# A change to a kernel

A Trainium2 kernel in Tile. Each change is traced through the code before it is run; then its result is given, and at the end why.

## The inputs

From the reference program:

~~~python
kernel_name = 'mk_seq_preln_d1_jaxref_r4_4589a2'
~~~

The reference program's inputs, by name, type and shape:

~~~text
L0_attn_hidden_states: float32 [4, 512, 512]
L0_attn_Wq: float32 [512, 1024]
L0_attn_Wk: float32 [512, 1024]
L0_attn_Wv: float32 [512, 2048]
L0_attn_Wg: float32 [512, 2048]
L0_attn_Ws: float32 [512, 1024]
L0_attn_Wo: float32 [2048, 512]
L0_attn_g_norm_weight: float32 [128]
L0_ffn_gate_w: float32 [512, 1536]
L0_ffn_up_w: float32 [512, 1536]
L0_ffn_down_w: float32 [1536, 512]
L0_ffn_gate_scale: float32 [1536]
L0_ffn_up_scale: float32 [1536]
L0_ffn_down_scale: float32 [512]
~~~

## The kernel

This version passes the check below.

~~~python
from contextlib import ExitStack
import concourse.bass as bass
import concourse.tile as tile
from concourse import mybir
from concourse._compat import with_exitstack
from concourse.masks import make_identity
F32 = mybir.dt.float32
F32R = mybir.dt.float32r
I32 = mybir.dt.int32
AF = mybir.ActivationFunctionType
ALU = mybir.AluOpType
AX = mybir.AxisListType
P = 128
EPS = 1e-5
@with_exitstack
def kernel_body(
    ctx: ExitStack,
    tc: tile.TileContext,
    x: bass.AP,
    Wq: bass.AP,
    Wk: bass.AP,
    Wv: bass.AP,
    Wg: bass.AP,
    Ws: bass.AP,
    Wo: bass.AP,
    g_norm: bass.AP,
    gate_w: bass.AP,
    up_w: bass.AP,
    down_w: bass.AP,
    gate_scale: bass.AP,
    up_scale: bass.AP,
    down_scale: bass.AP,
    out: bass.AP,
):
    nc = tc.nc
    B, T, D = x.shape
    DK = M = 64
    DV = 128
    H = Wq.shape[1] // DK
    FF = gate_w.shape[1]
    NT = T // P
    KC = D // P
    HG = 2
    NG = H // HG
    HM = HG * M
    HV = HG * DV
    TH = T // 2
    NH = NT * HG
    NFC = FF // P
    QSCALE = DK ** -0.5
    const = ctx.enter_context(tc.tile_pool(name="const", bufs=1))
    resid = ctx.enter_context(tc.tile_pool(name="resid", bufs=1))
    xpool = ctx.enter_context(tc.tile_pool(name="xpool", bufs=2))
    one = ctx.enter_context(tc.tile_pool(name="one", bufs=1))
    two = ctx.enter_context(tc.tile_pool(name="two", bufs=2))
    dram = ctx.enter_context(tc.tile_pool(name="dram", bufs=1, space=bass.MemoryType.DRAM))
    ps1 = ctx.enter_context(tc.tile_pool(name="ps1", bufs=1, space=bass.MemoryType.PSUM))
    ps2 = ctx.enter_context(tc.tile_pool(name="ps2", bufs=2, space=bass.MemoryType.PSUM))
    ps3 = ctx.enter_context(tc.tile_pool(name="ps3", bufs=3, space=bass.MemoryType.PSUM))
    turn = [0]
    def bank(name, n=None):
        if n is None:
            n = turn[0]
            turn[0] = (n + 1) % 3
        return ps1.tile([P, 512], F32, tag=f"bank{n}", name=name)
    ident = const.tile([P, P], F32, tag="ident", name="ident")
    make_identity(nc, ident)
    tri = const.tile([P, P], F32, tag="tri", name="tri")
    nc.gpsimd.memset(tri, 1.0)
    nc.gpsimd.affine_select(
        out=tri,
        in_=tri,
        compare_op=ALU.is_ge,
        fill=0.0,
        base=0,
        pattern=[[1, P]],
        channel_multiplier=-1,
    )
    mhalf = const.tile([P, NH], F32, tag="mhalf", name="mhalf")
    nc.gpsimd.memset(mhalf, -0.5)
    dsc = const.tile([P, D], F32, tag="dsc", name="dsc")
    NS = 2 * NFC + 1
    srow = const.tile([NS, P], F32, tag="srow", name="srow")
    scol = const.tile([P, NS], F32, tag="scol", name="scol")
    gwh = const.tile([P, 1], F32, tag="gwh", name="gwh")
    def load_scales():
        nc.gpsimd.dma_start(dsc, down_scale.partition_broadcast(P))
        nc.gpsimd.dma_start(srow[0:NFC, :], gate_scale.rearrange("(c p) -> c p", p=P))
        nc.gpsimd.dma_start(srow[NFC : 2 * NFC, :], up_scale.rearrange("(c p) -> c p", p=P))
        nc.gpsimd.dma_start(srow[2 * NFC : NS, :], g_norm.rearrange("(c p) -> c p", p=P))
    def scale_columns():
        pt = bank("ps_scol")
        nc.tensor.transpose(pt[:, :NS], srow, ident[:NS, :NS])
        nc.vector.tensor_copy(scol, pt[:, :NS])
        nc.vector.tensor_scalar_mul(gwh, scol[:, 2 * NFC : NS], 0.5)
    DELTA = 2.0 ** -12
    UNDER = 1.0 - 2.0 ** -13
    MATRICES = {"s": (Ws, HM), "k": (Wk, HM), "q": (Wq, HM), "v": (Wv, 2 * HV), "g": (Wg, HV)}
    wt = {}
    split = {}
    wo = {}
    work = []
    def other():
        if work:
            work.pop(0)[1]()
    def need(key):
        while any(name == key for name, _ in work):
            other()
    RAW = 1024
    raw, to_fetch = [], []
    for g in range(NG):
        names = [nm for nm in MATRICES if nm != "v" or g % 2 == 1 or g == 0]
        for nm in names:
            n = g if nm != "v" else 0 if g == 0 else (g + 1) // 2
            if nm != "v" or n < NG // 2:
                parts = max(1, KC * MATRICES[nm][1] // RAW)
                to_fetch += [(nm, n, part, KC // parts) for part in range(parts)]
    fetched = [0]
    def fetch():
        if to_fetch:
            nm, g, part, chunks = to_fetch.pop(0)
            src, width = MATRICES[nm]
            tag = f"raw{fetched[0] % 2}"
            fetched[0] += 1
            w = one.tile([P, RAW], F32, tag=tag, name=f"raw_{nm}_{g}_{part}")[:, : chunks * width]
            rows = src[part * chunks * P : (part + 1) * chunks * P, g * width : (g + 1) * width]
            nc.sync.dma_start(
                w.rearrange("p (c n) -> p c n", c=chunks), rows.rearrange("(c p) n -> p c n", p=P)
            )
            raw.append(w)
    def load_matrix(nm, g, first):
        width = MATRICES[nm][1]
        w = one.tile([P, 3, KC * width], F32R, tag=f"w_{nm}", name=f"w_{nm}_{g}")
        wt[nm] = w
        if not first:
            nc.sync.dma_start(w.bitcast(F32), split[nm, g])
            return
        scale = QSCALE if nm == "q" else 1.0
        pieces = KC * width // 512
        def source(n):
            per = min(pieces, RAW // 512)
            return raw[n // per - done[0]][:, n % per * 512 : (n % per + 1) * 512]
        done = [0]
        def high(n):
            nc.scalar.mul(w[:, 0, n * 512 : (n + 1) * 512], source(n), UNDER * scale)
        def rest(n):
            cols = slice(n * 512, (n + 1) * 512)
            hi, lo = w[:, 0, cols].bitcast(F32), w[:, 1, cols].bitcast(F32)
            if scale == 1.0:
                nc.vector.tensor_tensor(w[:, 1, cols], source(n), hi, ALU.subtract)
            else:
                nc.vector.scalar_tensor_tensor(
                    w[:, 1, cols], source(n), scale, hi, ALU.mult, ALU.subtract
                )
            nc.vector.scalar_tensor_tensor(w[:, 2, cols], hi, DELTA, lo, ALU.mult, ALU.subtract)
            if (n + 1) * 512 % RAW == 0 or n + 1 == pieces:
                raw.pop(0)
                done[0] += 1
                fetch()
            if n + 1 == pieces:
                split[nm, g] = dram.tile(
                    [P, 3, KC * width], F32, tag=f"split_{nm}_{g}", name=f"split_{nm}_{g}"
                )
                nc.sync.dma_start(split[nm, g], w.bitcast(F32))
        def step(n):
            if n + 1 < pieces:
                high(n + 1)
            rest(n)
        work.append((nm, lambda: high(0)))
        work.extend((nm, lambda n=n: step(n)) for n in range(pieces))
    def load_wo(g):
        wo[g] = one.tile([P, HG, D], F32, tag="w_o", name=f"w_o_{g}")
        nc.sync.dma_start(wo[g], Wo[g * HV : (g + 1) * HV, :].rearrange("(c p) n -> p c n", p=P))
    x1 = [resid.tile([P, NT, D], F32, tag=f"x1_{b}", name=f"x1_{b}") for b in range(B)]
    xs = {}
    def layernorm(b, which, n_bank=None):
        src = x1[b]
        dst = [
            xpool.tile([P, KC, T], F32R, tag=f"xs{i}", name=f"xs{which}_{b}_{i}")
            for i in range(4 - which)
        ]
        xs[b] = dst
        stats = two.tile([P, NT, 6], F32, tag="stats", name=f"stats{which}_{b}")
        mv = two.tile([P, NT, 2], F32, tag="mv", name=f"mv{which}_{b}")
        rstd = two.tile([P, NT], F32, tag="rstd", name=f"rstd{which}_{b}")
        xn, pts = {}, {}
        def measure(n):
            nc.vector.bn_stats(stats[:, n, :], src[:, n, :])
            nc.vector.bn_aggr(mv[:, n, :], stats[:, n, :])
            nc.vector.tensor_scalar_add(rstd[:, n : n + 1], mv[:, n, 1:2], EPS)
            nc.gpsimd.tensor_tensor(rstd[:, n : n + 1], rstd[:, n : n + 1], mhalf[:, n : n + 1], ALU.pow)
        def normalise(n):
            xn[n] = two.tile([P, D], F32, tag="xn", name=f"xn{which}_{b}_{n}")
            nc.vector.tensor_scalar(
                xn[n], src[:, n, :], mv[:, n, 0:1], rstd[:, n : n + 1], ALU.subtract, ALU.mult
            )
        def transposes(n):
            pt = bank(f"ps_xn{which}_{b}_{n}", n_bank).rearrange("p (c t) -> p c t", c=KC)
            for c in range(KC):
                nc.tensor.transpose(pt[:, c, :], xn[n][:, c * P : (c + 1) * P], ident)
            hi = dst[0][:, :, n * P : (n + 1) * P]
            if which == 1:
                nc.scalar.mul(hi, pt, UNDER)
            else:
                nc.scalar.copy(hi, pt)
            pts[n] = pt
        def parts(n):
            cols = slice(n * P, (n + 1) * P)
            hi, lo = dst[0][:, :, cols].bitcast(F32), dst[1][:, :, cols]
            nc.vector.tensor_tensor(lo, pts[n], hi, ALU.subtract)
            if which == 1:
                nc.vector.scalar_tensor_tensor(
                    dst[2][:, :, cols], lo.bitcast(F32), -1.0 / DELTA, hi, ALU.mult, ALU.add
                )
                nc.scalar.mul(lo, lo.bitcast(F32), 1.0 / DELTA)
        steps = [lambda n=n: measure(n) for n in range(NT)]
        steps.insert(2, lambda: normalise(0))
        steps.insert(4, lambda: normalise(1))
        for n in range(NT):
            steps.append(lambda n=n: transposes(n))
            if n + 2 < NT:
                steps.append(lambda n=n: normalise(n + 2))
            steps.append(lambda n=n: parts(n))
        return steps
    steps = []
    def next_steps(count=1):
        for _ in range(min(count, len(steps))):
            steps.pop(0)()
    QMAX = 464.0
    BIG = 3.0e38
    rounded = [
        dram.tile([P, 3, D], F32, tag=f"rounded_{c}", name=f"rounded_{c}") for c in range(NFC)
    ]
    to_round = [(c, m) for c in range(NFC) for m in range(3)]
    staged = []
    def stage():
        if to_round:
            c, m = to_round.pop(0)
            cols = slice(c * P, (c + 1) * P)
            w = one.tile([P, D], F32, tag="raw0", name=f"qw_{c}_{m}")
            if m < 2:
                src = (gate_w, up_w)[m][:, cols].rearrange("(c p) n -> p c n", p=P)
                nc.sync.dma_start(w.rearrange("p (c n) -> p c n", n=P), src)
            else:
                nc.sync.dma_start(w, down_w[cols, :])
            staged.append((c, m, w))
    def quantize():
        got = {}
        def first():
            c, m, w = got["w"] = staged.pop(0)
            at = one.tile([P, 2, D], F32, tag="raw1", name=f"q_{c}_{m}")
            a, t = got["a"], got["t"] = at[:, 0, :], at[:, 1, :]
            nc.vector.tensor_scalar(t.bitcast(I32), w.bitcast(I32), 0x7FFFFFFF, None, ALU.bitwise_and)
            nc.vector.tensor_scalar(a.bitcast(I32), w.bitcast(I32), 0x7F800000, None, ALU.bitwise_and)
        def second():
            a, t = got["a"], got["t"]
            nc.vector.tensor_scalar(t, t, QMAX, BIG, ALU.is_gt, ALU.mult)
            nc.vector.scalar_tensor_tensor(a, a, 2.0 ** -6, t, ALU.max, ALU.max)
        def third():
            (c, m, w), a, t = got["w"], got["a"], got["t"]
            nc.vector.scalar_tensor_tensor(t, a, 1.5 * 2.0 ** 20, w, ALU.mult, ALU.add)
            nc.vector.scalar_tensor_tensor(w, a, -1.5 * 2.0 ** 20, t, ALU.mult, ALU.add)
            nc.sync.dma_start(rounded[c][:, m, :], w)
            stage()
        return [first, second, third]
    def products(nm, c, col0, low):
        width = MATRICES[nm][1]
        return wt[nm][:, low, c * width + col0 : c * width + col0 + P]
    class Projection:
        def __init__(self, nm, b, col0, name):
            self.nm, self.b, self.col0, self.name = nm, b, col0, name
        def main(self, to):
            self.p = ps3.tile([P, T], F32, tag="proj", name=f"ps_{self.name}")
            for i in range(2):
                for c in range(KC):
                    nc.tensor.matmul(
                        self.p, products(self.nm, c, self.col0, i), xs[self.b][i][:, c, :],
                        start=(i == 0 and c == 0), stop=(i == 1 and c == KC - 1),
                    )
            self.to = to
            nc.scalar.mul(to, self.p, 1.0 + DELTA)
        def mixed(self):
            self.m = ps3.tile([P, T], F32, tag="proj", name=f"ps_{self.name}_m")
            for c in range(KC):
                nc.tensor.matmul(
                    self.m, products(self.nm, c, self.col0, 2), xs[self.b][2][:, c, :],
                    start=(c == 0), stop=(c == KC - 1),
                )
            nc.vector.tensor_tensor(self.to, self.to, self.m, ALU.subtract)
    def project(nm, b, name, to):
        p = Projection(nm, b, 0, name)
        p.main(to)
        p.mixed()
    def project_v(b, n, name, to):
        p = ps3.tile([P, 2 * HV], F32, tag="proj", name=f"ps_{name}")
        m = ps3.tile([P, 2 * HV], F32, tag="proj", name=f"ps_{name}_m")
        for dst, which in ((p, (0, 1)), (m, (2,))):
            for i in which:
                for c in range(KC):
                    nc.tensor.matmul(
                        dst,
                        xs[b][i][:, c, n * P : (n + 1) * P],
                        wt["v"][:, i, c * 2 * HV : (c + 1) * 2 * HV],
                        start=(i == which[0] and c == 0),
                        stop=(i == which[-1] and c == KC - 1),
                    )
            if dst is p:
                nc.scalar.mul(to, p, 1.0 + DELTA)
        nc.vector.tensor_tensor(to, to, m, ALU.subtract)
    def transpose_4(src, name):
        pt = bank(name).rearrange("p (n t) -> p n t", n=NT)
        for n in range(NT):
            s = src[:, n, :] if len(src.shape) == 3 else src[:, n * P : (n + 1) * P]
            nc.tensor.transpose(pt[:, n, :], s, ident)
        return pt
    def diagonal_blocks(lT, rT, name):
        pa = [bank(f"ps_{name}_{h}").rearrange("p (n t) -> p n t", n=NT) for h in range(HG)]
        for n in range(NT):
            cols = slice(n * P, (n + 1) * P)
            for h in range(HG):
                rows = slice(h * M, (h + 1) * M)
                nc.tensor.matmul(pa[h][:, n, :], lT[rows, cols], rT[rows, cols], start=True, stop=True)
        blocks = []
        for h in range(HG):
            a = one.tile([P, NT, P], F32, tag=f"a{h}", name=f"{name}_{h}")
            nc.vector.tensor_tensor(a, pa[h], tri.unsqueeze(1).to_broadcast([P, NT, P]), ALU.mult)
            blocks.append(a)
        return blocks
    def states(left, right, right0, width, name):
        pt = bank(name)[:, : (NT - 1) * width].rearrange("p (n w) -> p n w", w=width)
        for n in range(NT - 1):
            for h in range(HG):
                nc.tensor.matmul(
                    pt[h * M : (h + 1) * M, n, :],
                    left[:, n, h * M : (h + 1) * M],
                    right[:, n, right0 + h * width : right0 + (h + 1) * width],
                    start=True,
                    stop=True,
                )
        return pt
    def add_up(state, pt):
        nc.vector.tensor_copy(state[:, 0, :], pt[:, 0, :])
        for n in range(1, NT - 1):
            nc.vector.tensor_tensor(state[:, n, :], pt[:, n, :], state[:, n - 1, :], ALU.add)
    both_v = {}
    class Heads:
        def __init__(self, g, b):
            self.u, self.g, self.b = f"{g}_{b}", g, b
            self.v0 = g % 2 * HV
        def slots(self):
            self.eT = one.tile([P, T], F32, tag="eT", name=f"eT_{self.u}")
            project("s", self.b, f"s_{self.u}", self.eT)
            nc.vector.tensor_scalar(self.eT, self.eT, 32.0, -32.0, ALU.min, ALU.max)
            nc.scalar.activation(self.eT, self.eT, AF.Exp)
            self.rzT = one.tile([P, T], F32, tag="rzT", name=f"rzT_{self.u}")
        def keys(self):
            self.kT = one.tile([P, T], F32, tag="kT", name=f"kT_{self.u}")
            project("k", self.b, f"k_{self.u}", self.kT)
        def queries(self):
            self.qT = one.tile([P, T], F32, tag="qT", name=f"qT_{self.u}")
            project("q", self.b, f"q_{self.u}", self.qT)
        def values(self, n):
            if n == 0:
                both_v[self.b] = two.tile([P, NT, 2 * HV], F32, tag="v", name=f"v_{self.u}")
            project_v(self.b, n, f"v_{self.u}_{n}", both_v[self.b][:, n, :])
        def running_sum(self, half):
            cols = slice(half * TH, (half + 1) * TH)
            first = 0.0 if half == 0 else self.rzT[:, TH - 1 : TH]
            nc.vector.tensor_tensor_scan(
                self.rzT[:, cols], self.eT[:, cols], self.eT[:, cols], first, ALU.add, ALU.max
            )
        def inverse(self, n):
            cols = slice(n * P, (n + 1) * P)
            nc.vector.reciprocal(self.rzT[:, cols], self.rzT[:, cols])
        def turn_e(self):
            pt = transpose_4(self.eT, f"ps_e_{self.u}")
            self.e = one.tile([P, NT, HM], F32, tag="e", name=f"e_{self.u}")
            nc.scalar.copy(self.e, pt)
        def turn_k(self):
            pt = transpose_4(self.kT, f"ps_kn_{self.u}")
            self.kn = one.tile([P, NT, HM], F32, tag="kn", name=f"kn_{self.u}")
            nc.scalar.copy(self.kn, pt)
        def key_states(self):
            pt = states(self.kn, self.e, 0, M, f"ps_sk_{self.u}")
            self.sk = one.tile([P, NT - 1, M], F32, tag="sk", name=f"sk_{self.u}")
            add_up(self.sk, pt)
        def query_key(self):
            self.a = diagonal_blocks(self.kT, self.qT, f"a_{self.u}")
        def slot_scores(self):
            pok = ps2.tile([P, T], F32, tag="acc", name=f"ps_ok_{self.u}")
            for n in range(1, NT):
                cols = slice(n * P, (n + 1) * P)
                for h in range(HG):
                    rows = slice(h * M, (h + 1) * M)
                    nc.tensor.matmul(
                        pok[rows, cols], self.sk[rows, n - 1, :], self.qT[rows, cols],
                        start=(n == 1), stop=False,
                    )
            for n in range(NT):
                for h in range(HG):
                    rows = slice(h * M, (h + 1) * M)
                    nc.tensor.matmul(
                        pok[rows, n * P : (n + 1) * P],
                        self.e[:, n, rows],
                        self.a[h][:, n, :],
                        start=False,
                        stop=(n == NT - 1),
                    )
            self.okT = one.tile([P, T], F32, tag="kn", name=f"okT_{self.u}")
            nc.vector.tensor_tensor(self.okT, pok, self.rzT, ALU.mult)
        def softmax(self):
            pt = transpose_4(self.okT, f"ps_okn_{self.u}")
            pt = pt.rearrange("p n (h m) -> p (n h) m", m=M)
            mx = two.tile([P, NH], F32, tag="mx", name=f"mx_{self.u}")
            nc.vector.tensor_reduce(mx, pt, AX.X, ALU.max)
            nc.vector.tensor_scalar_mul(mx, mx, -1.0)
            self.ok = one.tile([P, NH, M], F32, tag="ok", name=f"ok_{self.u}")
            self.sm = two.tile([P, NH], F32, tag="sm", name=f"sm_{self.u}")
            for j in range(NH):
                nc.scalar.activation(
                    self.ok[:, j, :], pt[:, j, :], AF.Exp, bias=mx[:, j : j + 1],
                    accum_out=self.sm[:, j : j + 1],
                )
        def value_states(self):
            pt = states(self.e, both_v[self.b], self.v0, DV, f"ps_sv_{self.u}")
            self.sv = one.tile([P, NT - 1, DV], F32, tag="sv", name=f"sv_{self.u}")
            add_up(self.sv, pt)
        def slot_weights(self):
            ok = self.ok.rearrange("p (n h) m -> p n (h m)", h=HG)
            pt = transpose_4(ok, f"ps_w_{self.u}")
            self.wT = one.tile([P, T], F32, tag="kn", name=f"wT_{self.u}")
            nc.vector.tensor_tensor(self.wT, pt.rearrange("p n t -> p (n t)"), self.rzT, ALU.mult)
            nc.vector.scalar_tensor_tensor(self.sm, self.sm, EPS, self.sm, ALU.mult, ALU.mult)
        def weight_slot(self):
            self.bb = diagonal_blocks(self.eT, self.wT, f"b_{self.u}")
        def read_out(self):
            po = [
                ps2.tile([P, NT, DV], F32, tag="acc", name=f"ps_ov_{self.u}_{h}") for h in range(HG)
            ]
            for n in range(1, NT):
                for h in range(HG):
                    rows = slice(h * M, (h + 1) * M)
                    nc.tensor.matmul(
                        po[h][:, n, :],
                        self.wT[rows, n * P : (n + 1) * P],
                        self.sv[rows, n - 1, :],
                        start=(n == 1),
                        stop=False,
                    )
            for h in range(HG):
                for n in range(NT):
                    nc.tensor.matmul(
                        po[h][:, n, :],
                        self.bb[h][:, n, :],
                        both_v[self.b][:, n, self.v0 + h * DV : self.v0 + (h + 1) * DV],
                        start=False,
                        stop=(n == NT - 1),
                    )
            self.og = one.tile([P, HG, NT, DV], F32, tag="og", name=f"og_{self.u}")
            rs = two.tile([P, HG, NT], F32, tag="rs", name=f"rs_{self.u}")
            for h in range(HG):
                for n in range(NT):
                    nc.scalar.activation(
                        self.og[:, h, n, :], po[h][:, n, :], AF.Square, accum_out=rs[:, h, n : n + 1]
                    )
            nc.vector.scalar_tensor_tensor(
                rs, rs, 1.0 / DV, self.sm.rearrange("p (n h) -> p h n", h=HG), ALU.mult, ALU.add
            )
            nc.gpsimd.tensor_tensor(rs, rs, mhalf.rearrange("p (h n) -> p h n", h=HG), ALU.pow)
            for h in range(HG):
                for n in range(NT):
                    nc.scalar.activation(
                        self.og[:, h, n, :], po[h][:, n, :], AF.Copy, scale=rs[:, h, n : n + 1]
                    )
        def gate_main(self, h):
            if h == 0:
                self.sg = one.tile([P, HG, T], F32, tag="sg", name=f"sg_{self.u}")
            self.pg = Projection("g", self.b, h * DV, f"g_{self.u}_{h}")
            self.pg.main(self.sg[:, h, :])
        def gate_mixed(self, h):
            self.pg.mixed()
        def gate_silu(self, h):
            th = one.tile([P, T], F32, tag="th", name=f"th_{self.u}_{h}")
            nc.scalar.activation(th, self.sg[:, h, :], AF.Tanh, scale=0.5)
            nc.vector.scalar_tensor_tensor(
                self.sg[:, h, :], th, 1.0, self.sg[:, h, :], ALU.add, ALU.mult
            )
        def turn_output(self, h):
            if h == 0:
                self.oT = one.tile([P, HG, T], F32, tag="oT", name=f"oT_{self.u}")
            pt = transpose_4(self.og[:, h], f"ps_oT_{self.u}_{h}")
            nc.vector.scalar_tensor_tensor(
                self.oT[:, h, :], pt.rearrange("p n t -> p (n t)"), gwh, self.sg[:, h, :],
                ALU.mult, ALU.mult,
            )
        def project_output(self, n):
            pp = ps3.tile([P, D], F32, tag="proj", name=f"ps_o_{self.u}_{n}")
            for h in range(HG):
                nc.tensor.matmul(
                    pp,
                    self.oT[:, h, n * P : (n + 1) * P],
                    wo[self.g][:, h, :],
                    start=(h == 0),
                    stop=(h == HG - 1),
                )
            to = x1[self.b][:, n, :]
            nc.vector.tensor_tensor(to, to, pp, ALU.add)
    def attention(g, b, before, load):
        X = Heads(g, b)
        even = g % 2 == 0
        def output(n):
            if before:
                before.project_output(n)
        need("s")
        X.slots()
        load("s")
        if before:
            before.turn_output(0)
        other()
        need("k")
        X.keys()
        X.running_sum(0)
        load("k")
        if before:
            before.turn_output(1)
        need("q")
        X.queries()
        X.running_sum(1)
        X.inverse(0)
        load("q")
        X.turn_e()
        X.inverse(1)
        X.turn_k()
        next_steps()
        if even:
            need("v")
            X.values(0)
        else:
            output(0)
        X.inverse(2)
        X.key_states()
        if even:
            X.values(1)
        other()
        X.query_key()
        X.inverse(3)
        next_steps()
        if even:
            X.values(2)
            X.values(3)
            load("v")
        else:
            output(1)
        other()
        X.slot_scores()
        next_steps()
        X.value_states()
        other()
        need("g")
        X.gate_main(0)
        X.softmax()
        X.gate_mixed(0)
        other()
        output(0 if even else 2)
        next_steps()
        X.gate_main(1)
        X.slot_weights()
        X.gate_silu(0)
        X.gate_mixed(1)
        load("g")
        if even:
            output(1)
            other()
            output(2)
        next_steps()
        X.weight_slot()
        other()
        X.gate_silu(1)
        output(3)
        load("o")
        next_steps()
        other()
        X.read_out()
        next_steps(2)
        other()
        other()
        return X
    PLACES = (
        ["w_s", "w_k", "w_q", "w_v", "w_v", "w_v", "w_v", "w_g", "w_g", "xs2", "v", "xs2"]
    )
    SHARED = {"w_v": 4, "w_g": 2}
    fw = {}
    shared = {}
    def load_ffn(c):
        tag = PLACES[c]
        if tag in SHARED:
            if tag not in shared:
                w = one.tile([P, SHARED[tag], 3, D], F32R, tag=tag, name=f"wf_{c}")
                shared[tag] = [w[:, i] for i in range(SHARED[tag])]
            w = shared[tag].pop(0)
        else:
            pool = {"xs2": xpool, "v": two}.get(tag, one)
            w = pool.tile([P, 3, D], F32R, tag=tag, name=f"wf_{c}")
        nc.sync.dma_start(w.bitcast(F32), rounded[c])
        fw[c] = [w[:, i, :] for i in range(3)]
    def project_split(w, b, name):
        pp = ps3.tile([P, T], F32, tag="proj", name=name)
        for c in range(KC):
            for k in range(2):
                nc.tensor.matmul(
                    pp,
                    w[:, c * P : (c + 1) * P],
                    xs[b][k][:, c, :],
                    start=(c == 0 and k == 0),
                    stop=(c == KC - 1 and k == 1),
                )
        return pp
    KEPT = 3
    def ffn_hidden(b, c):
        u = f"{b}_{c}"
        gs = scol[:, c : c + 1]
        us = scol[:, NFC + c : NFC + c + 1]
        pg = project_split(fw[c][0], b, f"ps_fg_{u}")
        act = one.tile([P, T], F32, tag=("th", "kn")[c % 2], name=f"act_{u}")
        nc.scalar.activation(act, pg, AF.Silu, scale=gs)
        pu = project_split(fw[c][1], b, f"ps_fu_{u}")
        h = one.tile([P, T], F32, tag=("a0", "a1")[c % 2], name=f"h_{u}")
        nc.vector.scalar_tensor_tensor(h, pu, us, act, ALU.mult, ALU.mult)
        at = c - NFC + KEPT if b == B - 1 else -1
        tag = ("sg", "og", "oT")[at] if at >= 0 else ("raw0", "raw1")[c % 2]
        both = one.tile([P, 2, T], F32R, tag=tag, name=f"both_{u}")
        hi, lo = both[:, 0, :], both[:, 1, :]
        nc.scalar.copy(hi, h)
        nc.vector.tensor_tensor(lo, h, hi.bitcast(F32), ALU.subtract)
        return hi, lo
    def ffn_down(b, chunks, sums):
        def end(n):
            y = two.tile([P, D], F32, tag="xn", name=f"y_{b}_{n}")
            nc.vector.tensor_tensor(y, sums[n], dsc, ALU.mult)
            nc.vector.tensor_tensor(x1[b][:, n, :], x1[b][:, n, :], y, ALU.add)
            nc.sync.dma_start(out[b, n * P : (n + 1) * P, :], x1[b][:, n, :])
        last = chunks[-1][0] == NFC - 1
        for n in (2, 3, 0, 1):
            for c, parts in chunks:
                for k in range(2):
                    nc.tensor.matmul(
                        sums[n],
                        parts[k][:, n * P : (n + 1) * P],
                        fw[c][2],
                        start=(c == 0 and k == 0),
                        stop=(c == NFC - 1 and k == 1),
                    )
            if last and n > 1:
                end(n)
        if last:
            for n in range(2):
                end(n)
    EVERY = {
        mybir.EngineType.PE,
        mybir.EngineType.DVE,
        mybir.EngineType.Activation,
        mybir.EngineType.Pool,
        mybir.EngineType.SP,
    }
    with tc.manual_schedule(engines=EVERY):
        blocks = x[0].rearrange("(n p) d -> p n d", p=P)
        for n in range(NT):
            (nc.scalar if n % 2 else nc.sync).dma_start(x1[0][:, n, :], blocks[:, n, :])
        fetch()
        fetch()
        for nm in MATRICES:
            load_matrix(nm, 0, True)
        load_wo(0)
        first = layernorm(0, 1)
        for i, step in enumerate(first):
            step()
            if i == 6:
                other()
        for b in range(1, B):
            nc.sync.dma_start(x1[b], x[b].rearrange("(n p) d -> p n d", p=P))
        load_scales()
        units = [(g, b) for b0 in range(0, B, 2) for g in range(NG) for b in (b0, b0 + 1)]
        before = None
        to_come = [3 * NFC]
        for i, (g, b) in enumerate(units):
            last = i + 1 == len(units)
            def load(nm):
                after = (i + 1 + 2 * (nm == "v")) // 2 * 2
                if nm == "o":
                    if b % 2 == 0 and i > 0:
                        load_wo(g)
                elif b % 2 == 1 and after < len(units):
                    n = units[after][0]
                    load_matrix(nm, n // 2 if nm == "v" else n, after < len(units) // 2)
            if i == 0 or (g, b) == (0, 2):
                steps += layernorm(b + 1, 1)
            elif (g, b) == (NG - 1, 1):
                steps += layernorm(2, 1)
            elif last:
                steps += layernorm(0, 2)
            if (g, b) == (0, 2):
                assert not to_fetch and not raw
                stage()
            if b > 1:
                for _ in range(min(2 if g == 0 else 3 if g % 2 else 2, to_come[0])):
                    work += [("round", f) for f in quantize()]
                    to_come[0] -= 1
            before = attention(g, b, before, load)
            next_steps(len(steps))
            if i == 0:
                scale_columns()
        while work:
            other()
        assert not to_round and not staged
        for c in range(NFC):
            load_ffn(c)
        prev, kept = None, []
        for b in range(B):
            for c in range(NFC):
                h = ffn_hidden(b, c)
                if b == 0 and 0 < c < 3:
                    before.turn_output(c - 1)
                if b == 0 and 2 < c < 3 + NT:
                    before.project_output(c - 3)
                if c == 1 and b + 1 < B:
                    steps += layernorm(b + 1, 2, 2)
                if prev is not None:
                    pb, pc, parts = prev
                    if pc == 0:
                        sums = [
                            ps2.tile([P, D], F32, tag="acc", name=f"ps_fd_{pb}_{n}") for n in range(2)
                        ]
                        sums += [bank(f"ps_fe_{pb}_{n}", n) for n in range(2)]
                    if pb == B - 1 and pc >= NFC - KEPT:
                        kept.append((pc, parts))
                    else:
                        ffn_down(pb, [(pc, parts)], sums)
                if c > 1:
                    next_steps(2)
                prev = (b, c, h)
        ffn_down(B - 1, kept + [(c, h)], sums)
_INS = [
    "L0_attn_hidden_states",
    "L0_attn_Wq",
    "L0_attn_Wk",
    "L0_attn_Wv",
    "L0_attn_Wg",
    "L0_attn_Ws",
    "L0_attn_Wo",
    "L0_attn_g_norm_weight",
    "L0_ffn_gate_w",
    "L0_ffn_up_w",
    "L0_ffn_down_w",
    "L0_ffn_gate_scale",
    "L0_ffn_up_scale",
    "L0_ffn_down_scale",
]
_OUTS = [((4, 512, 512), "float32")]
def kernel(**inputs):
    import numpy as _np
    import concourse.bacc as _bacc
    import concourse.tile as _tile
    from concourse import mybir as _mybir
    from concourse.bass_utils import run_bass_kernel_spmd as _run
    nc = _bacc.Bacc("TRN2", target_bir_lowering=False, num_devices=1)
    arrays, args = {}, []
    for name in _INS:
        a = _np.ascontiguousarray(inputs[name])
        arrays[f"in_{name}_dram"] = a
        args.append(nc.dram_tensor(f"in_{name}_dram", a.shape, _mybir.dt.from_np(a.dtype), kind="ExternalInput").ap())
    for i, (shape, dtype) in enumerate(_OUTS):
        dt = _mybir.dt.from_np(_np.dtype(dtype))
        args.append(nc.dram_tensor(f"out_{i}_dram", shape, dt, kind="ExternalOutput").ap())
    with _tile.TileContext(nc) as tc:
        kernel_body(tc, *args)
    r = _run(nc, [arrays], core_ids=[0])
    got = tuple(r.results[0][f"out_{i}_dram"] for i in range(len(_OUTS)))
    return got[0]
~~~

## The check

Each version is built for the chip and then run in the instruction-level simulator with its race detector on. The run must end, and the outputs must be finite and agree with the reference within bounds. A version can fail by a data race, a semaphore race, a deadlock, NaN or inf, wrong values, a read of memory that it has not written, or a refusal by the build. The simulator fills memory that was never written with NaN and refuses most reads of bytes that still belong to an earlier tile. Tile gives a tile its slot at its first write; tiles of one tag take their slots in the order in which the code first writes them, while other ready work may be reordered; a deadlock over slots is found when the kernel is built. The race detector takes semaphore waits and drains, with what follows from them, as order. Queue order serves between TensorE's matmuls and transposes, except in the row-tile case below; on another engine it does not order a compute instruction's write after an earlier compute instruction's read, whatever the distance. It also counts as data races, when nothing orders them, two engines on one PSUM bank and 32-partition quadrant, reads included; two matmuls from different row tiles of one tiling mode into one bank and quadrant; and two Pool instructions in which different Q7 cores both read or both write the same 16 partitions, the cores being counted from each operand's start partition. A wait on an engine's compute instruction covers its earlier compute instructions. Most reads of SBUF or PSUM bytes last written under another tensor's name are refused, padding included.

## Change 1, to the kernel above

~~~diff
--- before.py
+++ after.py
@@ -78,11 +78,15 @@
     )
     mhalf = const.tile([P, NH], F32, tag="mhalf", name="mhalf")
     nc.gpsimd.memset(mhalf, -0.5)
+    QMAX = 464.0
+    limits = const.tile([P, 2], F32, tag="limits", name="limits")
+    nc.gpsimd.memset(limits[:, 0:1], -QMAX)
+    nc.gpsimd.memset(limits[:, 1:2], 2.0 ** -6)
     dsc = const.tile([P, D], F32, tag="dsc", name="dsc")
     NS = 2 * NFC + 1
     srow = const.tile([NS, P], F32, tag="srow", name="srow")
     scol = const.tile([P, NS], F32, tag="scol", name="scol")
-    gwh = const.tile([P, 1], F32, tag="gwh", name="gwh")
+    gw = scol[:, 2 * NFC : NS]
     def load_scales():
         nc.gpsimd.dma_start(dsc, down_scale.partition_broadcast(P))
         nc.gpsimd.dma_start(srow[0:NFC, :], gate_scale.rearrange("(c p) -> c p", p=P))
@@ -92,7 +96,6 @@
         pt = bank("ps_scol")
         nc.tensor.transpose(pt[:, :NS], srow, ident[:NS, :NS])
         nc.vector.tensor_copy(scol, pt[:, :NS])
-        nc.vector.tensor_scalar_mul(gwh, scol[:, 2 * NFC : NS], 0.5)
     DELTA = 2.0 ** -12
     UNDER = 1.0 - 2.0 ** -13
     MATRICES = {"s": (Ws, HM), "k": (Wk, HM), "q": (Wq, HM), "v": (Wv, 2 * HV), "g": (Wg, HV)}
@@ -171,6 +174,10 @@
     def load_wo(g):
         wo[g] = one.tile([P, HG, D], F32, tag="w_o", name=f"w_o_{g}")
         nc.sync.dma_start(wo[g], Wo[g * HV : (g + 1) * HV, :].rearrange("(c p) n -> p c n", p=P))
+    steps = []
+    def next_step():
+        if steps:
+            steps.pop(0)()
     x1 = [resid.tile([P, NT, D], F32, tag=f"x1_{b}", name=f"x1_{b}") for b in range(B)]
     xs = {}
     def layernorm(b, which, n_bank=None):
@@ -213,20 +220,33 @@
                     dst[2][:, :, cols], lo.bitcast(F32), -1.0 / DELTA, hi, ALU.mult, ALU.add
                 )
                 nc.scalar.mul(lo, lo.bitcast(F32), 1.0 / DELTA)
-        steps = [lambda n=n: measure(n) for n in range(NT)]
-        steps.insert(2, lambda: normalise(0))
-        steps.insert(4, lambda: normalise(1))
-        for n in range(NT):
-            steps.append(lambda n=n: transposes(n))
+        if (b, which) == (0, 1):
+            for n in range(NT):
+                measure(n)
+                if n > 0:
+                    normalise(n - 1)
+                    transposes(n - 1)
+                if n > 1:
+                    parts(n - 2)
+                if n == 1:
+                    other()
+            normalise(NT - 1)
+            transposes(NT - 1)
+            parts(NT - 2)
+            parts(NT - 1)
+            return
+        key = f"xn{which}_{b}_"
+        todo = [(key + "m", lambda n=n: measure(n)) for n in range(NT)]
+        todo.insert(2, (key + "0", lambda: normalise(0)))
+        todo.insert(4, (key + "1", lambda: normalise(1)))
+        work[:0] = todo
+        def step(n):
+            need(key + str(n))
+            transposes(n)
+            work.insert(0, (f"xs_{b}", lambda: parts(n)))
             if n + 2 < NT:
-                steps.append(lambda n=n: normalise(n + 2))
-            steps.append(lambda n=n: parts(n))
-        return steps
-    steps = []
-    def next_steps(count=1):
-        for _ in range(min(count, len(steps))):
-            steps.pop(0)()
-    QMAX = 464.0
+                work.insert(1, (key + str(n + 2), lambda: normalise(n + 2)))
+        steps.extend(lambda n=n: step(n) for n in range(NT))
     BIG = 3.0e38
     rounded = [
         dram.tile([P, 3, D], F32, tag=f"rounded_{c}", name=f"rounded_{c}") for c in range(NFC)
@@ -237,7 +257,8 @@
         if to_round:
             c, m = to_round.pop(0)
             cols = slice(c * P, (c + 1) * P)
-            w = one.tile([P, D], F32, tag="raw0", name=f"qw_{c}_{m}")
+            tag = "qw" if (3 * c + m) % 2 else "raw0"
+            w = one.tile([P, D], F32, tag=tag, name=f"qw_{c}_{m}")
             if m < 2:
                 src = (gate_w, up_w)[m][:, cols].rearrange("(c p) n -> p c n", p=P)
                 nc.sync.dma_start(w.rearrange("p (c n) -> p c n", n=P), src)
@@ -250,12 +271,13 @@
             c, m, w = got["w"] = staged.pop(0)
             at = one.tile([P, 2, D], F32, tag="raw1", name=f"q_{c}_{m}")
             a, t = got["a"], got["t"] = at[:, 0, :], at[:, 1, :]
-            nc.vector.tensor_scalar(t.bitcast(I32), w.bitcast(I32), 0x7FFFFFFF, None, ALU.bitwise_and)
+            nc.scalar.activation(t, w, AF.Abs)
+            nc.scalar.activation(t, t, AF.Relu, bias=limits[:, 0:1])
+            nc.scalar.activation(t, t, AF.Identity, bias=limits[:, 1:2], scale=BIG)
+        def second():
+            (c, m, w), a, t = got["w"], got["a"], got["t"]
             nc.vector.tensor_scalar(a.bitcast(I32), w.bitcast(I32), 0x7F800000, None, ALU.bitwise_and)
-        def second():
-            a, t = got["a"], got["t"]
-            nc.vector.tensor_scalar(t, t, QMAX, BIG, ALU.is_gt, ALU.mult)
-            nc.vector.scalar_tensor_tensor(a, a, 2.0 ** -6, t, ALU.max, ALU.max)
+            nc.vector.tensor_tensor(a, a, t, ALU.max)
         def third():
             (c, m, w), a, t = got["w"], got["a"], got["t"]
             nc.vector.scalar_tensor_tensor(t, a, 1.5 * 2.0 ** 20, w, ALU.mult, ALU.add)
@@ -287,9 +309,11 @@
                     start=(c == 0), stop=(c == KC - 1),
                 )
             nc.vector.tensor_tensor(self.to, self.to, self.m, ALU.subtract)
-    def project(nm, b, name, to):
+    def project(nm, b, name, to, between=None):
         p = Projection(nm, b, 0, name)
         p.main(to)
+        if between:
+            between()
         p.mixed()
     def project_v(b, n, name, to):
         p = ps3.tile([P, 2 * HV], F32, tag="proj", name=f"ps_{name}")
@@ -353,25 +377,24 @@
             nc.vector.tensor_scalar(self.eT, self.eT, 32.0, -32.0, ALU.min, ALU.max)
             nc.scalar.activation(self.eT, self.eT, AF.Exp)
             self.rzT = one.tile([P, T], F32, tag="rzT", name=f"rzT_{self.u}")
-        def keys(self):
+        def keys(self, between):
             self.kT = one.tile([P, T], F32, tag="kT", name=f"kT_{self.u}")
-            project("k", self.b, f"k_{self.u}", self.kT)
-        def queries(self):
+            project("k", self.b, f"k_{self.u}", self.kT, between)
+        def queries(self, between):
             self.qT = one.tile([P, T], F32, tag="qT", name=f"qT_{self.u}")
-            project("q", self.b, f"q_{self.u}", self.qT)
+            project("q", self.b, f"q_{self.u}", self.qT, between)
         def values(self, n):
             if n == 0:
                 both_v[self.b] = two.tile([P, NT, 2 * HV], F32, tag="v", name=f"v_{self.u}")
             project_v(self.b, n, f"v_{self.u}_{n}", both_v[self.b][:, n, :])
-        def running_sum(self, half):
-            cols = slice(half * TH, (half + 1) * TH)
-            first = 0.0 if half == 0 else self.rzT[:, TH - 1 : TH]
-            nc.vector.tensor_tensor_scan(
-                self.rzT[:, cols], self.eT[:, cols], self.eT[:, cols], first, ALU.add, ALU.max
-            )
-        def inverse(self, n):
-            cols = slice(n * P, (n + 1) * P)
-            nc.vector.reciprocal(self.rzT[:, cols], self.rzT[:, cols])
+        def running_sum(self):
+            self.z = one.tile([P, T], F32, tag="kn", name=f"z_{self.u}")
+            nc.vector.tensor_tensor_scan(self.z, self.eT, self.eT, 0.0, ALU.add, ALU.max)
+            nc.scalar.activation(self.rzT, self.z, AF.Ln)
+            nc.scalar.activation(self.rzT, self.rzT, AF.Exp, scale=-1.0)
+        def inverse(self):
+            nc.vector.scalar_tensor_tensor(self.z, self.z, -1.0, self.rzT, ALU.mult, ALU.mult)
+            nc.vector.scalar_tensor_tensor(self.rzT, self.z, 2.0, self.rzT, ALU.add, ALU.mult)
         def turn_e(self):
             pt = transpose_4(self.eT, f"ps_e_{self.u}")
             self.e = one.tile([P, NT, HM], F32, tag="e", name=f"e_{self.u}")
@@ -413,14 +436,15 @@
             pt = pt.rearrange("p n (h m) -> p (n h) m", m=M)
             mx = two.tile([P, NH], F32, tag="mx", name=f"mx_{self.u}")
             nc.vector.tensor_reduce(mx, pt, AX.X, ALU.max)
-            nc.vector.tensor_scalar_mul(mx, mx, -1.0)
             self.ok = one.tile([P, NH, M], F32, tag="ok", name=f"ok_{self.u}")
+            nc.vector.tensor_tensor(
+                self.ok, pt, mx.unsqueeze(2).to_broadcast([P, NH, M]), ALU.subtract
+            )
+            nc.scalar.activation(self.ok, self.ok, AF.Exp)
             self.sm = two.tile([P, NH], F32, tag="sm", name=f"sm_{self.u}")
-            for j in range(NH):
-                nc.scalar.activation(
-                    self.ok[:, j, :], pt[:, j, :], AF.Exp, bias=mx[:, j : j + 1],
-                    accum_out=self.sm[:, j : j + 1],
-                )
+        def softmax_sum(self):
+            nc.vector.tensor_reduce(self.sm, self.ok, AX.X, ALU.add)
+            nc.vector.scalar_tensor_tensor(self.sm, self.sm, EPS, self.sm, ALU.mult, ALU.mult)
         def value_states(self):
             pt = states(self.e, both_v[self.b], self.v0, DV, f"ps_sv_{self.u}")
             self.sv = one.tile([P, NT - 1, DV], F32, tag="sv", name=f"sv_{self.u}")
@@ -430,7 +454,6 @@
             pt = transpose_4(ok, f"ps_w_{self.u}")
             self.wT = one.tile([P, T], F32, tag="kn", name=f"wT_{self.u}")
             nc.vector.tensor_tensor(self.wT, pt.rearrange("p n t -> p (n t)"), self.rzT, ALU.mult)
-            nc.vector.scalar_tensor_tensor(self.sm, self.sm, EPS, self.sm, ALU.mult, ALU.mult)
         def weight_slot(self):
             self.bb = diagonal_blocks(self.eT, self.wT, f"b_{self.u}")
         def read_out(self):
@@ -459,19 +482,21 @@
             self.og = one.tile([P, HG, NT, DV], F32, tag="og", name=f"og_{self.u}")
             rs = two.tile([P, HG, NT], F32, tag="rs", name=f"rs_{self.u}")
             for h in range(HG):
-                for n in range(NT):
-                    nc.scalar.activation(
-                        self.og[:, h, n, :], po[h][:, n, :], AF.Square, accum_out=rs[:, h, n : n + 1]
-                    )
+                nc.scalar.activation(self.og[:, h], po[h], AF.Square)
+                nc.vector.tensor_reduce(rs[:, h, :], self.og[:, h], AX.X, ALU.add)
             nc.vector.scalar_tensor_tensor(
                 rs, rs, 1.0 / DV, self.sm.rearrange("p (n h) -> p h n", h=HG), ALU.mult, ALU.add
             )
             nc.gpsimd.tensor_tensor(rs, rs, mhalf.rearrange("p (h n) -> p h n", h=HG), ALU.pow)
-            for h in range(HG):
-                for n in range(NT):
-                    nc.scalar.activation(
-                        self.og[:, h, n, :], po[h][:, n, :], AF.Copy, scale=rs[:, h, n : n + 1]
-                    )
+            self.po, self.rs = po, rs
+        def scale_output(self):
+            nc.vector.tensor_tensor(
+                self.og[:, 0], self.po[0], self.rs[:, 0].unsqueeze(2).to_broadcast([P, NT, DV]), ALU.mult
+            )
+            for n in range(NT):
+                nc.scalar.activation(
+                    self.og[:, 1, n, :], self.po[1][:, n, :], AF.Copy, scale=self.rs[:, 1, n : n + 1]
+                )
         def gate_main(self, h):
             if h == 0:
                 self.sg = one.tile([P, HG, T], F32, tag="sg", name=f"sg_{self.u}")
@@ -481,16 +506,18 @@
             self.pg.mixed()
         def gate_silu(self, h):
             th = one.tile([P, T], F32, tag="th", name=f"th_{self.u}_{h}")
-            nc.scalar.activation(th, self.sg[:, h, :], AF.Tanh, scale=0.5)
-            nc.vector.scalar_tensor_tensor(
-                self.sg[:, h, :], th, 1.0, self.sg[:, h, :], ALU.add, ALU.mult
-            )
+            nc.scalar.activation(th, self.sg[:, h, :], AF.Exp, scale=-1.0)
+            nc.scalar.activation(th, th, AF.Ln, bias=1.0)
+            nc.scalar.activation(th, th, AF.Exp, scale=-1.0)
+            return th
+        def gate_mult(self, h, th):
+            nc.vector.tensor_tensor(self.sg[:, h, :], self.sg[:, h, :], th, ALU.mult)
         def turn_output(self, h):
             if h == 0:
                 self.oT = one.tile([P, HG, T], F32, tag="oT", name=f"oT_{self.u}")
             pt = transpose_4(self.og[:, h], f"ps_oT_{self.u}_{h}")
             nc.vector.scalar_tensor_tensor(
-                self.oT[:, h, :], pt.rearrange("p n t -> p (n t)"), gwh, self.sg[:, h, :],
+                self.oT[:, h, :], pt.rearrange("p n t -> p (n t)"), gw, self.sg[:, h, :],
                 ALU.mult, ALU.mult,
             )
         def project_output(self, n):
@@ -511,49 +538,53 @@
         def output(n):
             if before:
                 before.project_output(n)
+        need(f"xs_{b}")
         need("s")
         X.slots()
         load("s")
         if before:
-            before.turn_output(0)
+            before.scale_output()
         other()
         need("k")
-        X.keys()
-        X.running_sum(0)
+        X.keys(X.running_sum)
         load("k")
-        if before:
-            before.turn_output(1)
+        other()
         need("q")
-        X.queries()
-        X.running_sum(1)
-        X.inverse(0)
+        X.queries(X.inverse)
         load("q")
         X.turn_e()
-        X.inverse(1)
-        X.turn_k()
-        next_steps()
         if even:
+            X.turn_k()
             need("v")
             X.values(0)
-        else:
-            output(0)
-        X.inverse(2)
-        X.key_states()
-        if even:
+            if before:
+                before.turn_output(0)
+            X.key_states()
             X.values(1)
-        other()
-        X.query_key()
-        X.inverse(3)
-        next_steps()
-        if even:
+            other()
+            if before:
+                before.turn_output(1)
+            X.query_key()
             X.values(2)
+            other()
+            next_step()
             X.values(3)
             load("v")
         else:
+            if before:
+                before.turn_output(0)
+            X.turn_k()
+            if before:
+                before.turn_output(1)
+            X.key_states()
+            X.query_key()
+            output(0)
+            other()
+            next_step()
             output(1)
         other()
         X.slot_scores()
-        next_steps()
+        next_step()
         X.value_states()
         other()
         need("g")
@@ -561,27 +592,28 @@
         X.softmax()
         X.gate_mixed(0)
         other()
+        th = X.gate_silu(0)
         output(0 if even else 2)
-        next_steps()
+        next_step()
         X.gate_main(1)
+        X.gate_mult(0, th)
         X.slot_weights()
-        X.gate_silu(0)
+        X.softmax_sum()
         X.gate_mixed(1)
         load("g")
+        th = X.gate_silu(1)
         if even:
             output(1)
             other()
             output(2)
-        next_steps()
+        next_step()
         X.weight_slot()
-        other()
-        X.gate_silu(1)
+        X.gate_mult(1, th)
         output(3)
         load("o")
-        next_steps()
         other()
+        next_step()
         X.read_out()
-        next_steps(2)
         other()
         other()
         return X
@@ -671,11 +703,7 @@
         for nm in MATRICES:
             load_matrix(nm, 0, True)
         load_wo(0)
-        first = layernorm(0, 1)
-        for i, step in enumerate(first):
-            step()
-            if i == 6:
-                other()
+        layernorm(0, 1)
         for b in range(1, B):
             nc.sync.dma_start(x1[b], x[b].rearrange("(n p) d -> p n d", p=P))
         load_scales()
@@ -693,20 +721,21 @@
                     n = units[after][0]
                     load_matrix(nm, n // 2 if nm == "v" else n, after < len(units) // 2)
             if i == 0 or (g, b) == (0, 2):
-                steps += layernorm(b + 1, 1)
+                layernorm(b + 1, 1)
             elif (g, b) == (NG - 1, 1):
-                steps += layernorm(2, 1)
+                layernorm(2, 1)
             elif last:
-                steps += layernorm(0, 2)
+                layernorm(0, 2)
             if (g, b) == (0, 2):
                 assert not to_fetch and not raw
                 stage()
             if b > 1:
-                for _ in range(min(2 if g == 0 else 3 if g % 2 else 2, to_come[0])):
+                for _ in range(min(0 if units[i] == (0, 2) else 3 if g % 2 else 2, to_come[0])):
                     work += [("round", f) for f in quantize()]
                     to_come[0] -= 1
             before = attention(g, b, before, load)
-            next_steps(len(steps))
+            while steps:
+                next_step()
             if i == 0:
                 scale_columns()
         while work:
@@ -714,16 +743,20 @@
         assert not to_round and not staged
         for c in range(NFC):
             load_ffn(c)
+        assert not work and not steps
         prev, kept = None, []
         for b in range(B):
+            need(f"xs_{b}")
             for c in range(NFC):
                 h = ffn_hidden(b, c)
+                if b == 0 and c == 0:
+                    before.scale_output()
                 if b == 0 and 0 < c < 3:
                     before.turn_output(c - 1)
                 if b == 0 and 2 < c < 3 + NT:
                     before.project_output(c - 3)
                 if c == 1 and b + 1 < B:
-                    steps += layernorm(b + 1, 2, 2)
+                    layernorm(b + 1, 2, 2)
                 if prev is not None:
                     pb, pc, parts = prev
                     if pc == 0:
@@ -736,7 +769,10 @@
                     else:
                         ffn_down(pb, [(pc, parts)], sums)
                 if c > 1:
-                    next_steps(2)
+                    for _ in range(2):
+                        other()
+                    if c > 5:
+                        next_step()
                 prev = (b, c, h)
         ffn_down(B - 1, kept + [(c, h)], sums)
 _INS = [
~~~

### Trace

1. Hunks in order.
- `limits` [P,2] is added on Pool, and `gwh` is replaced by `gw`, a view of `scol`.
- `steps` now advances one at a time through `next_step`.
- `layernorm` runs inline for (0,1). Otherwise it puts measures and normalises at the front of `work` and keeps four `step(n)` in `steps`.
- `stage` alternates tags `qw`/`raw0`; `quantize` moves its threshold to ScalarE.
- `project` gains `between`. `running_sum` uses a `kn` tile `z` plus Ln/Exp, and `inverse` is one Newton step.
- `softmax` and `softmax_sum` use whole-tile instructions; `read_out` leaves `po` and `rs` for `scale_output`; `gate_silu` is split from `gate_mult`.
- `attention` is reordered, and the unit loop and FFN loop use the new queues.

2. Constants. `limits` columns are memset before `quantize` reads them as [P,1] SBUF biases. `gw` is a [P,1] view of `scol[:, 24:25]` with NFC = 12 from the twelve `PLACES`. It is written by `scale_columns()` after unit 0, and `turn_output` first reads it in unit 1. The lost factor 0.5 matches the new silu, which multiplies by a full sigmoid instead of 1 + tanh(x/2). Closed.

3. Space, taking D = 512 and 8 heads.
- const with 32-byte rounding: 512+512+32+32+2048+512+128 = 3776.
- resid: 32768. xpool: 3·2·8192 = 49152.
- `one` before: raw 8192, weights 55296, `w_o` 4096, eT/rzT/kT/qT 8192, e 2048, kn 2048, sk 768, a0/a1 4096, ok 2048, sv 1536, og/sg/oT 12288, th 2048, giving 102656. With `qw` 2048 it is 104704.
- two: 2·10496 = 20992.
The sum is 211392 bytes against about 208 KiB. It fits by about 1,400 bytes.

4. `z` in tag `kn`: written in `running_sum`, last read in `inverse`, which runs between `main` and `mixed` of queries. `turn_k` writes the next `kn` tile later in code, and the previous `wT` was last read in the earlier unit's `read_out`. Slot order is consistent. The Newton step forms (2 − z·r)·r, which is right.

5. `po` held across units: two `acc` slots hold them until `scale_output` in the next unit, which precedes that unit's `slot_scores` allocation of `acc`. For the last unit, `scale_output` runs at c == 0, before `sums` is allocated at c == 1. The slots are freed in time.

6. `quantize`: |w|−464 through Relu, times 3e38, plus 2^-6, then max with the exponent bits. Below the threshold `t` is 2^-6. Above it, the value is huge if the excess is not tiny. ScalarE reads `w` and writes `t`; VectorE consumes `t` afterwards with Tile's waits. `stage` starts with one tile, and each `third` stages one more, so alternating the tag leaves one tile live per tag. No hang appears here.

7. The new layernorm queue. Question: does every `measure(n)` precede `normalise(n)`? `todo` starts as [m0,m1,m2,m3]. After `todo.insert(2, ...)` it is [m0,m1,n0,m2,m3], and after `todo.insert(4, ...)` it is [m0,m1,n0,m2,n1,m3]. `step(n)` does `work.insert(0, ... parts(n))` and `work.insert(1, ... normalise(n + 2))`. So n2 goes near the front, ahead of anything not yet popped. This is safe only if m2 has already been popped when step(0) runs.

8. Unit 0: `layernorm(1, 1)` puts the six ahead of the "s" loads. `need("s")` pops from the front until no "s" remains, so all six run first. Then step(0) finds all measures done, and parts and n2/n3 are safe. `while steps: next_step()` and `need("xs_1")` finish the rest before unit 1. Closed for this unit.

9. Unit (NG−1,1), i = 7 with NG = 4: `layernorm(2, 1)` is queued. What else is in `work`? The loads made in unit 5 were first-time loads for g = 3, and `other()` calls drained them before unit 7; unit 6's `b % 2 == 1` test fails, so it queues nothing. V in unit 5 had `after` = 8, and `8 < 8` is false, so it only issued a DMA. The loads in unit 7 also have `first` false. Rounding is queued only for b > 1. Thus `work` = [m0,m1,n0,m2,n1,m3], and `need("s")`, `need("k")` and `need("q")` pop nothing.

10. Counting calls in unit 7, with `even` false because the last g is odd:
- `other()` after `before.scale_output()`: m0.
- `other()` after `load("k")`: m1.
- `other()` after `output(0)`: n0.
- `next_step()` → step(0): `need("xn1_2_0")` finds nothing; transposes(0); work = [p0,n2,m2,n1,m3].
- `other()` after `output(1)`: p0.
- After `slot_scores`, `next_step()` → step(1): `need("xn1_2_1")` pops n2, then m2, then n1.
So `normalise(2)` is emitted before `measure(2)`.

11. What `normalise(2)` reads: `mv[:, 2, 0:1]` and `rstd[:, 2:3]` of `mv1_2` and `rstd1_2`. Only columns 0 and 1 have been written under those names. Tags `mv` and `rstd` have two slots; `mv1_0` and `mv1_1` took them, so `mv1_2` reuses the slot of `mv1_0`, and column 2 still holds that tile's bytes. Tile builds dependencies from emitted accesses, so the later write can only be ordered after this read. `manual_schedule` lists all engines, so the scheduler does not move m2 forward, and doing so would break the read-then-write order anyway.

12. Does the same happen elsewhere? Unit (0,2), even branch: four `other()` calls pop m0,m1,n0,m2 before step(0). Then p0 is popped, step(1) pops n2 and n1 and leaves [p1,n3,m3], and the following pops reach n3 before m3. The rounding count there is 0. That is a second instance, later.

13. Weighing: the queue inversion is fixed when the program is traced, so no schedule avoids it. Space, slots, operand forms and formulas showed no earlier failure. The forecast is that the simulator refuses VectorE's read of `mv1_2` column 2 in `normalise(2)` of `layernorm(2, 1)`, since those bytes belong to an earlier tile.

Verdict before the run: it reads memory that it has not written, or goes out of bounds (chance of passing: 4 in 100).

### Result

The version deadlocked.

~~~text
DeadlockException: Deadlock detected!
Tile ps_b_7_1_0_5334 (needed by I-5336, InstMatmult from kernel.py::346) is waiting for a slot of tag 'bank0' of pool 'ps1' (bufs=1); all of that tag's slots are held by ps_xn1_2_2_5290.
Tile w_o_0_5751 (needed by I-5752, InstDMACopy from kernel.py::176) is waiting for a slot of tag 'w_o' of pool 'one' (bufs=1); all of that tag's slots are held by w_o_7_5025.
If the tiles on a line above must be live at the same time, raise bufs= for their tag or give some of them another tag.
  line 810, in kernel: with _tile.TileContext(nc) as tc:
~~~

## Trying a fix

`ps_b_7_1_0` in `weight_slot` waits for `bank0`, held by `ps_xn1_2_2`, so NG is 8 and the unit is (7,1). There `step(2)` transposes and queues `parts(2)`, that bank's last reader. The odd branch calls no `other()` before the next `next_step()`. `slot_weights` takes the next bank, `step(3)` the third and puts `parts(3)` in front by `work.insert(0, ...)`. `weight_slot` comes back to `bank0` with `parts(2)` still queued. The line on `w_o_0` concerns a later load behind this block. A repair must emit `parts(n - 1)` before `transposes(n)`; `step` covers every caller. The same inserts let `normalise(2)` and `normalise(3)` precede their measures, as steps 10 to 12 found, so `step` must first drain the measures too.

~~~diff
--- before.py
+++ after.py
@@ -242,5 +242,7 @@
         work[:0] = todo
         def step(n):
+            need(key + "m")
             need(key + str(n))
+            need(f"xs_{b}")
             transposes(n)
             work.insert(0, (f"xs_{b}", lambda: parts(n)))
~~~

In unit (7,1) `step(0)` now drains m2, n1 and m3, and `step(3)` drains `parts(2)` before taking a bank; `parts(3)` follows `weight_slot`, which needs only the other two banks. `normalise(3)` may still precede `normalise(2)`, harmlessly, since both measures and both `xn` slots are ready. The `bank` calls stay at 403, which is 1 modulo 3, as the FFN's fixed banks need. Values or an operand form of the other hunks remain the risk. Chance of passing: 82 in 100.

The patched version passed the check.

The pass confirms the cure for the check: each part is emitted before the next transposes, and every measure before the first. The word "must" in the try was too strong: emitting `parts(2)` anywhere before `weight_slot` asks for `bank0` would also break this cycle. The run does not test either added line alone, and nothing ran on a chip. What is given up is some deferral: measures in `step(0)`, and parts(2) in odd-group units, move ahead of transposes. `work.insert(1, ...)` can still put `normalise(3)` before `normalise(2)`, which is harmless here.

## Why change 1 failed

The rule that decides the case is the slot rule given with the check: tiles of one tag are first written in code order, and a slot is free only after the last use of its earlier tile. `tc.manual_schedule(engines=EVERY)` evidently keeps the emitted order on each engine, so a last reader emitted behind the next first write closes a cycle when that reader, or work ahead of it on its engine, waits for that write; here `parts(2)` stands on VectorE behind `weight_slot`'s read of `ps_b_7_1_0`.

Before the change, `steps` was one list in which parts(n) stood ahead of transposes(n + 1), so parts(n) was always emitted before transposes(n + 1) asked for a bank.

The second fault, found in steps 10 to 12, has its own rule: a read depends on writes emitted before it, so each measure must be emitted ahead of its `normalise`.

On a chip. The build stops while the instructions are being ordered, so no program exists and nothing reaches a chip.

The trace in hindsight. Step 10 holds as far as it goes, but it stops at `step(1)`. Carried on to `X.weight_slot()`, the same queue count would have met the deadlock. No step visited the lifetimes of the rotating banks: step 5 checked only `acc`. Step 13 was false in declaring slots free of an earlier failure, and so was its forecast of a refused read in the simulator.

Step 9's "i = 7 with NG = 4" rested on an assumed eight heads. With eight groups the unit is i = 15 and `after < len(units)` holds there. The loads due are still only DMAs, because `first` is false, so the queue argument survives for any odd last group.

The inversion in steps 10 to 12 does stand in the failing code. It would be met only after a build, and no run shows it. The patched version removes it with `need(key + "m")`, which drains every measure before the first transposes.

To carry over. When a change defers the last read of a tile whose slot will be reused, such as a rotating PSUM bank, into a work queue under a fixed engine order, count that tag's requests and the queue pops in each branch until the slot is asked for again, and check that the deferred read is emitted first.
